# A change to a kernel

A Trainium2 kernel in raw Bass. Each change is traced through the code before it is run; then its result is given, and at the end why.

## The inputs

From the reference program:

~~~python
kernel_name = 'mk_decoder_postln_d2_seqx_r8_daa6f8'
~~~

The reference program's inputs, by name, type and shape:

~~~text
x: float32 [64, 64, 128]
ctx_1024: float32 [64, 64, 128]
mask_BxS2_bk0: bool [64, 64]
L0_attn_Wq: float32 [128, 128]
L0_attn_bq: float32 [128]
L0_attn_Wk: float32 [128, 128]
L0_attn_bk: float32 [128]
L0_attn_Wv: float32 [128, 128]
L0_attn_bv: float32 [128]
L0_attn_Wo: float32 [128, 128]
L0_attn_bo: float32 [128]
L0_attn_rel_bias: float32 [16, 257]
L0_xattn_Wq: float32 [128, 128]
L0_xattn_Wk: float32 [128, 128]
L0_xattn_Wv: float32 [128, 128]
L0_xattn_Wo: float32 [128, 128]
L0_ffn_Ws1: float32 [128, 64]
L0_ffn_Ws2: float32 [64, 128]
L0_ffn_W1: float32 [8, 128, 64]
L0_ffn_W2: float32 [8, 64, 128]
L0_ffn_Wr: float32 [128, 8]
L1_attn_proj_mat: float32 [8, 128]
L1_attn_Wq: float32 [128, 128]
L1_attn_bq: float32 [128]
L1_attn_Wk: float32 [128, 128]
L1_attn_bk: float32 [128]
L1_attn_Wv: float32 [128, 128]
L1_attn_bv: float32 [128]
L1_attn_Wo: float32 [128, 128]
L1_attn_bo: float32 [128]
L1_xattn_g1: float32 [128]
L1_xattn_b1: float32 [128]
L1_xattn_g2: float32 [128]
L1_xattn_b2: float32 [128]
L1_xattn_Wq: float32 [128, 1024]
L1_xattn_Wkv: float32 [128, 2048]
L1_xattn_Wout: float32 [1024, 128]
L1_ffn_norm1_w: float32 [128]
L1_ffn_w1: float32 [512, 128]
L1_ffn_act_scale: float32 [1]
L1_ffn_act_bias: float32 [1]
L1_ffn_norm2_w: float32 [512]
L1_ffn_w2: float32 [128, 512]
~~~

## The kernel

This version passes the check below. Parts that the changes do not touch are left out, as marked.

~~~python
from contextlib import ExitStack
import numpy as np
import concourse.bass as bass
from concourse import mybir
F32 = mybir.dt.float32
BF16 = mybir.dt.bfloat16
I32 = mybir.dt.int32
ALU = mybir.AluOpType
ACT = mybir.ActivationFunctionType
AX = mybir.AxisListType
P = 128
S = 64
B = 64
H = 16
DH = 8
NT = B * S // P
# ... lines 17 to 32 left out
def columns(widths):
    at, where = 0, {}
    for name, width in widths.items():
        where[name] = (at, at + width)
        at += width
    return where, at
# ... lines 39 to 44 left out
class Chain:
    def __init__(self, eng, sem, i, per):
        self.eng, self.sem, self.at, self.n = eng, sem, Count(i, per), 0
    def __call__(self, ins):
        self.n += 1
        ins.then_inc(self.sem, 1)
        self.eng.wait_ge(self.sem, self.at(self.n))
class Norm:
    def __init__(self, sb):
        self.sums, self.stats, self.moments = sb("sums", [P, T, P]), sb("stats", [P, T, 6]), sb("mom", [P, T, 2])
def residual_group(nc, c, norm, step, i, branch, x):
    step(nc.vector.tensor_tensor(norm.sums[:, :, :], branch, x, ALU.add))
    for t in range(T):
        last = nc.vector.bn_stats(norm.stats[:, t, :], norm.sums[:, t, :])
    step(last)
    nc.vector.tensor_scalar(c["stream"][:, bass.ds(i * T, T), :], norm.sums[:, :, :], 1.0, None, ALU.mult)
    for t in range(T):
        last = nc.vector.bn_aggr(norm.moments[:, t, :], norm.stats[:, t, :])
# ... lines 63 to 66 left out
def self_and_cross_attention_phase(nc, ctx, c, name):
    sb = lambda n, shape, dt=F32: ctx.enter_context(nc.sbuf_tensor(n, shape, dt))
    sem = lambda n: c["sem"](n)
    w, k = c["w"], c["const"]
    stream, moments, rstd, ps = c["stream"], c["moments"], c["rstd"], c["psum"]
# ... lines 72 to 93 left out
    a = {n: sem("a_" + n) for n in (shared + "scores softened based").split()}
    s = {n: sem("c_" + n) for n in (shared + "ctx_in0 ctx_in1 ctx_in2 staged ctx_stats ctx_measured cT_sb roped q16 qx rough").split()}
    variances, roots, inverses = sem("ac_variances"), sem("ac_roots"), sem("ac_inverses")
    with nc.Block() as block:
        @block.sync
        def _(sp):
            c["load_rest"](sp)
            for d in range(D):
                if d >= CTX_RING:
                    sp.wait_ge(s["xT_ps"], d - CTX_RING + 1)
                    sp.wait_ge(s["ctx_stats"], d - CTX_RING + 1)
                sp.dma_start(cs[:, d % CTX_RING, :, :], c["ctx"][:, 2 * d:2 * d + 2, :]).then_inc(s[f"ctx_in{d % CTX_RING}"], 16)
        @block.tensor
        def _(pe):
# ... lines 108 to 128 left out
            def a_scores(n):
# ... lines 130 to 134 left out
                for b in range(2):
                    for half in range(2):
                        rows = slice(half * S, half * S + S)
                        last = nc.tensor.matmul(ps[b * S:(b + 1) * S, half, :], a_QT[rows, d % 2, t * P + b * S:t * P + (b + 1) * S],
# ... lines 139 to 184 left out
            def rough(n):
# ... lines 186 to 192 left out
                for b in range(2):
                    for half in range(2):
                        rows = slice(half * S, half * S + S)
                        last = nc.tensor.matmul(ps[b * S:(b + 1) * S, half, :], QT16[rows, d % DUOS, t * P + b * S:t * P + (b + 1) * S],
                                                KX[rows, n % 2, b, :, :], start=True, stop=True)
                last.then_inc(s["rough"], 1)
            def scores(n):
# ... lines 200 to 206 left out
                for b in range(2):
                    for e in range(2):
                        for half in range(2):
                            rows = slice(half * S, half * S + S)
                            out = ps[e * S:e * S + S, TURNED + half, :].rearrange("p (j b q) -> p b j q", b=2, q=S)[:, b, :, :]
# ... lines 212 to 303 left out
        def _(act):
# ... lines 305 to 310 left out
            def a_project_in(d):
# ... lines 312 to 315 left out
                nc.scalar.activation(a_KT[:, d % 2, :], ps[:, IN2, 0:W], ACT.Identity, bias=w("a_bk")).then_inc(a["proj_sb"], 1)
                nc.scalar.activation(a_QT[:, d % 2, :], ps[:, IN2, W:2 * W], ACT.Identity, bias=c["bq_scaled"][:, :],
# ... lines 318 to 339 left out
            def exponent(n, s, of, scale):
# ... lines 341 to 344 left out
                nc.scalar.activation(of["probT"][:, n % 2, :, :], turned, ACT.Exp, scale=scale).then_inc(s["pT_sb"], 1)
# ... lines 346 to 393 left out
        def _(dve):
            def a_values(d):
# ... lines 396 to 398 left out
                for par in range(2):
# ... lines 400 to 402 left out
                    last = nc.vector.tensor_tensor(A["V2"][rows, d % V_RING, :, :, par * DH:(par + 1) * DH], src,
                                                   bv.unsqueeze(1).to_broadcast([S, BD, PAIRS, DH]), ALU.add)
                last.then_inc(a["v_sb"], 1)
            def a_soften(n):
# ... lines 407 to 411 left out
                nc.vector.tensor_tensor(a_prob[:, n % 2, :, :], ps[:, 0:2, :].rearrange("p a (h q) -> p (a h) q", q=S),
                                        c["relbias"][:, :, :], ALU.add).then_inc(a["softened"], 1)
                dve.wait_ge(a["softened"], n + 1)
                nc.vector.tensor_reduce(A["top"][:, n % 2, :], a_prob[:, n % 2, :, :], AX.X, ALU.max, negate=True).then_inc(a["tops"], 1)
# ... lines 416 to 450 left out
            def row_tops(n):
# ... lines 452 to 454 left out
                nc.vector.tensor_reduce(C["top"][:, n % 2, :], ps[:, 0:2, :].rearrange("p a (h q) -> p (a h) q", q=S), AX.X, ALU.max, negate=True
# ... lines 456 to 468 left out
            def residual(d, s, ready):
# ... lines 470 to 473 left out
                nc.vector.tensor_tensor(x, ps[:, OUT, 0:W].rearrange("p (t d) -> p t d", d=P), x, ALU.add).then_inc(s["out_read"], 1)
# ... lines 475 to 491 left out
            def variance(tiles, s):
                dve.wait_ge(s["measured"], tiles.stop)
                nc.vector.tensor_scalar(rstd[:, tiles], moments[:, tiles, 1], LN_EPS, None, ALU.add).then_inc(variances, 1)
# ... lines 495 to 580 left out
        def _(pool):
# ... lines 582 to 590 left out
            def with_bias(d):
                pool.wait_ge(a["xT_ps"], d + 1)
                nc.gpsimd.tensor_tensor(stream[:, 2 * d:2 * d + 2, :], stream[:, 2 * d:2 * d + 2, :],
                                        w("a_bo").unsqueeze(1).to_broadcast([P, 2, P]), ALU.add).then_inc(a["based"], 1)
            def queries_and_keys(d):
# ... lines 596 to 602 left out
                nc.gpsimd.tensor_tensor(QT[:, d % DUOS, :], ropes[:, 0, :], ropes[:, 1, :], ALU.add).then_inc(s["proj_sb"], 1)
                nc.gpsimd.tensor_tensor(KT[:, d % DUOS, :], ropes[:, 2, :], ropes[:, 3, :], ALU.add).then_inc(s["proj_sb"], 1)
# ... lines 605 to 621 left out
def experts_and_fourier_phase(nc, ctx, c, name):
    sb = lambda n, shape, dt=F32: ctx.enter_context(nc.sbuf_tensor(f"{name}_{n}", shape, dt))
    s = {n: c["sem"](f"{name}_{n}") for n in (
        "consts lifted staged based xT_ps xT_sb k_ps k_sb v_ps v_sb q_ps q_sb z_ps reduced rounded wrapped feats kv_ps kv_sb kvT_ps kvT_sb o_ps o_sb "
        "y_ps kept steps out_read mats_in ab_ps ab_sb mask_in ctx_in var root scales var2 root2 masked latents latent_steps0 latent_steps1").split()}
    e = {n: c["sem"](f"e_{n}") for n in (
        "staged xT_ps xT_sb logits_ps logits_read gap expgap router_steps barred up relued hidden lowered out_read measured "
        "variances roots inverses").split()}
    w, ps = c["w"], c["psum"]
# ... lines 631 to 670 left out
    logits, best, chosen = (room[:, at:at + T * E].rearrange("p (t e) -> p t e", e=E) for at in (3072, 3104, 3136))
# ... lines 672 to 695 left out
    with nc.Block() as block:
        @block.sync
        def _(sp):
            sp.dma_start(mats, c["l_mats"]).then_inc(s["mats_in"], 16)
            sp.dma_start(c["l_mask"][:, :], c["mask"]).then_inc(s["mask_in"], 16)
            sp.wait_ge(s["q_ps"], G)
            sp.dma_start(craw, c["ctx"][:, 0:2, :]).then_inc(s["ctx_in"], 16)
        @block.tensor
        def _(pe):
# ... lines 705 to 814 left out
            def latent_products(r):
# ... lines 816 to 821 left out
                for h in range(8 * (r % 2), 8 * (r % 2) + 8):
                    par = h % 2
                    rows = slice(par * S, par * S + S)
                    at = (h % 8 // 2) * P
                    last = nc.tensor.matmul(ps[:, 6 + par, at:at + P], mats[rows, of, h // 2, :], mats[rows, of + 1, h // 2, :],
# ... lines 827 to 855 left out
            def combine(g):
# ... lines 857 to 859 left out
                for t in range(T):
                    for q in range(Q4):
                        for half in range(2):
                            at = ((t % 2 * 2 + half) * Q4 + q) * P
                            toks = slice(t * P + half * S, t * P + half * S + S)
                            last = nc.tensor.matmul(ps[half * S:half * S + S, 6, t * P:(t + 1) * P], oT[:, q, toks], w("f_wo")[:, at:at + P],
# ... lines 866 to 918 left out
        def _(act):
# ... lines 920 to 928 left out
            def exponent(g):
                act.wait_ge(e["gap"], g + 1)
                nc.scalar.activation(gap, gap, ACT.Exp).then_inc(e["expgap"], 1)
# ... lines 932 to 945 left out
            def features(N):
# ... lines 947 to 967 left out
                nc.scalar.activation(cos, view(wrap[:, N % RING, :]), ACT.Sin, bias=half_pi[:, :], scale=-TWO_PI).then_inc(s["feats"], 1)
            def lift(N):
                act.wait_ge(s["z_ps"], N + 1)
                nc.scalar.activation(lifted[:, lifts_before(N) % 2, :], angles_at(N), ACT.Copy, bias=MAGIC).then_inc(s["lifted"], 1)
# ... lines 972 to 1044 left out
        def _(dve):
# ... lines 1046 to 1061 left out
            def bars(g):
                dve.wait_ge(e["expgap"], g + 1)
                nc.vector.tensor_scalar(gap, gap, 1.0, None, ALU.add).then_inc(e["router_steps"], 1)
# ... lines 1065 to 1074 left out
            def e_residual(g):
# ... lines 1076 to 1078 left out
                nc.vector.tensor_tensor(x, ps[:, OUT + g % 2, :].rearrange("p (t d) -> p t d", d=P), x, ALU.add).then_inc(e["out_read"], 1)
# ... lines 1080 to 1089 left out
            def variance(tiles):
                nc.vector.tensor_scalar(rstd[:, tiles], moments[:, tiles, 1], LN_EPS, None, ALU.add).then_inc(e["variances"], 1)
# ... lines 1092 to 1099 left out
            def keys(g):
                dve.wait_ge(s["k_ps"], g + 1)
                nc.vector.tensor_scalar(kT[:, :], ps[:, k_bank(g), :], turn_scale, kb[:, :], ALU.mult, ALU.add).then_inc(s["k_sb"], 1)
            def values(g):
                dve.wait_ge(s["v_ps"], g + 1)
                for n in range(4):
                    odd, b = divmod(n, 2)
                    half = slice(b * S, (b + 1) * S)
                    v = ps[half, x_bank(g), :].rearrange("p (a o h d) -> p o a h d", o=2, h=H, d=DH)[:, odd, :, :, :]
                    last = nc.vector.scalar_tensor_tensor(
                        vS[half, odd, :, :, n * DH:(n + 1) * DH], v, 1.0 / M,
                        vb[half, :].rearrange("p (h d) -> p h d", d=DH).unsqueeze(1).to_broadcast([S, T // 2, H, DH]), ALU.mult, ALU.add)
                last.then_inc(s["v_sb"], 1)
            def queries(g):
                dve.wait_ge(s["q_ps"], g + 1)
                nc.vector.tensor_scalar(qT[:, :], ps[:, k_bank(g), :], turn_scale, qb[:, :], ALU.mult, ALU.add).then_inc(s["q_sb"], 1)
            def reduce_(N):
# ... lines 1117 to 1120 left out
                else:
                    dve.wait_ge(s["z_ps"], N + 1)
                    nc.vector.tensor_scalar(whole[:, :], z, MAGIC, MAGIC, ALU.add, ALU.subtract).then_inc(s["rounded"], 1)
# ... lines 1124 to 1134 left out
            def residual(g):
# ... lines 1136 to 1138 left out
                nc.vector.tensor_tensor(x, ps[:, 6, :].rearrange("p (t d) -> p t d", d=P), x, ALU.add).then_inc(s["out_read"], 1)
# ... lines 1140 to 1142 left out
                last.then_inc(s["steps"], 1)
                dve.wait_ge(s["steps"], g + 1)
# ... lines 1145 to 1147 left out
            def variances():
                dve.wait_ge(s["mask_in"], 16)
                nc.vector.tensor_scalar(keep[:, :], c["l_mask"][:, 0:NT], 1.0, None, ALU.mult)
                nc.vector.tensor_scalar(drop[:, :], c["l_mask"][:, 0:NT], -1.0, 1.0, ALU.mult, ALU.add).then_inc(s["masked"], 1)
                dve.wait_ge(s["kept"], G - 1)
                nc.vector.tensor_scalar(c["rstd"][:, 0:MEASURED], c["moments"][:, 0:MEASURED, 1], LN_EPS, None, ALU.add)
                nc.vector.tensor_scalar(rstdc[:, :], c["ctx_moments"][:, :, 1], LN_EPS, None, ALU.add).then_inc(s["var"], 1)
            def scales():
# ... lines 1156 to 1164 left out
                nc.vector.tensor_scalar(rstd2[:, 0:MEASURED], rstd2[:, 0:MEASURED], LN_EPS, None, ALU.add).then_inc(s["var2"], 1)
# ... lines 1166 to 1174 left out
            def first_latents():
# ... lines 1176 to 1182 left out
                nc.vector.tensor_tensor(lat[:, :, :], gx[:, 0, :, :], wide(w("l_b2")), ALU.add).then_inc(s["latent_steps0"], 1)
# ... lines 1184 to 1231 left out
                            values(g + 1)
                        if n == KEYS + 7:
                            queries(g + 1)
                if g >= 1 and n == 4:
                    residual(g - 1)
        @block.gpsimd
        def _(pool):
            nc.gpsimd.tensor_tensor(projX[:, :, :], w("f_proj").unsqueeze(1).to_broadcast([P, H, M]),
                                    c["const"]("headmask").unsqueeze(2).to_broadcast([P, H, M]), ALU.mult).then_inc(s["consts"], 1)
            for g in range(G):
                if g >= 1:
                    pool.wait_ge(s["xT_ps"], g)
                    pool.wait_ge(s["based"], g)
                if (g + 1) * T > LATE.start:
                    pool.wait_ge(e["inverses"], 3)
                if g >= 1:
                    for t in range(T):
                        tile = g * T + t
                        last = nc.gpsimd.tensor_scalar(xs[:, t, :], c["stream"][:, tile, :], c["moments"][:, tile, 0:1],
                                                       c["rstd"][:, tile:tile + 1], ALU.subtract, ALU.mult)
                    last.then_inc(s["staged"], 1)
                pool.wait_ge(s["staged"], g + 1)
                nc.gpsimd.tensor_tensor(c["stream"][:, g * T:(g + 1) * T, :], xs[:, :, :],
                                        w("f_bo").unsqueeze(1).to_broadcast([P, T, P]), ALU.add).then_inc(s["based"], 1)
            pool.wait_ge(s["latents"], 1)
            nc.gpsimd.tensor_tensor(gx[:, 1, :, :], cx[:, :, :], wide(w("l_g1")), ALU.mult).then_inc(s["latent_steps1"], 1)
            pool.wait_ge(s["latent_steps1"], 1)
            nc.gpsimd.tensor_tensor(cx[:, :, :], gx[:, 1, :, :], wide(w("l_b1")), ALU.add).then_inc(s["latent_steps1"], 1)
            pool.wait_ge(s["latent_steps1"], 2)
            pool.wait_ge(s["masked"], 1)
            nc.gpsimd.tensor_tensor(gx[:, 1, :, :], cx[:, :, :], first_two(keep), ALU.mult).then_inc(s["latent_steps1"], 1)
            pool.wait_ge(s["latent_steps1"], 3)
            pool.wait_ge(s["latent_steps0"], 4)
            nc.gpsimd.tensor_tensor(cx[:, :, :], gx[:, 0, :, :], gx[:, 1, :, :], ALU.add)
def latents_bitlinear_phase(nc, ctx, c, name, out):
    sb = lambda n, shape, dt=F32: ctx.enter_context(nc.sbuf_tensor(f"{name}_{n}", shape, dt))
    s = {n: c["sem"](f"{name}_{n}") for n in (
# ... lines 1269 to 1275 stand in the diff
    out = out.rearrange("(n k) s d -> (k s) n d", k=2)
    QB = 4
    Q = B // QB
    TQ = 2
    HID = 512
    HC = HID // P
    MAGIC = 1.5 * 2.0 ** 23
    EPS_NORM, EPS_Q = 1e-8, 1e-5
    rstd2, rstdc, keep, drop, bias = c["l_rstd2"], c["l_rstdc"], c["l_keep"], c["l_drop"], sb("bias", [P, B])
    LATE = slice((G - 1) * T, NT)
    A, N = c["l_A"], c["l_N"]
    mask = c["l_mask"]
    mags, wscale = sb("mags", [P, 2]), sb("wscale", [P, 2])
    ones32 = sb("ones32", [P, P])
    wq, wmean, eps = sb("wq", [P, 2, HID], BF16), sb("wmean", [P, 2]), sb("eps", [P, 1])
    raw = [w("b_w1"), w("b_w2")]
    craw, lat, cx = sb("craw", [P, 2, TQ, P]), c["l_lat"], c["l_cx"]
    gx = sb("gx", [P, 2, TQ, P])
    XT, XT16 = sb("XT", [P, 3, QB, 2, S]), sb("XT16", [P, 3, QB, 2, S], BF16)
# ... lines 1295 to 1301 stand in the diff
    yT = sb("yT", [P, TQ * P])
    stats, mom1, mom3 = sb("stats", [P, TQ, 6]), sb("mom1", [P, TQ, 2]), sb("mom3", [P, TQ, 2])
    roots = sb("roots", [P, 2, TQ])
    xn, xi, xiT = sb("xn", [P, TQ, P]), sb("xi", [P, TQ, P], BF16), sb("xiT", [P, TQ * P], BF16)
    amax, xscale, deq = sb("amax", [P, TQ]), sb("xscale", [P, TQ]), sb("deq", [P, TQ])
    r, hh, hn = sb("r", [P, TQ, HID]), sb("hh", [P, TQ, HID]), sb("hn", [P, TQ, HID])
    ss2, amax2, hscale, deq2 = sb("ss2", [P, TQ]), sb("amax2", [P, TQ]), sb("hscale", [P, TQ]), sb("deq2", [P, TQ])
    hi, hiT = sb("hi", [P, TQ, HID], BF16), sb("hiT", [P, TQ, HID], BF16)
    z3, std3, normed = sb("z3", [P, TQ, P]), sb("std3", [P, TQ]), sb("normed", [P, 2, TQ, P])
    FIRST, LAST = -9, B + 26
    RO, SC, GA, SU, YB = 0, 2, 4, 6, 7
    def job(step, first):
        n, rest = divmod(step - first, QB)
        return n if rest == 0 and 0 <= n < Q else None
    def chunk(step, first):
        n, k = divmod(step - first, QB)
        return (n, k) if 0 <= n < Q else (None, None)
    def heads_at(q, k):
        return GA if q == 0 and k % 2 == 1 else RO
    with nc.Block() as block:
        @block.sync
        def _(sp):
            def context_in(q):
                if q >= 3:
                    sp.wait_ge(s["scaled"], q - 1)
                sp.dma_start(craw[:, q % 2, :, :], c["ctx"][:, TQ * q:TQ * q + TQ, :]).then_inc(s[f"ctx_in{q % 2}"], 16)
            def spread(p):
                sp.wait_ge(s["recip"], p + 1)
                if p >= 2:
# ... lines 1331 to 1338 stand in the diff
            context_in(1)
            context_in(2)
            for i in range(FIRST, LAST):
                if i % 2 == 0 and 0 <= i - 2 < B:
                    spread((i - 2) // 2)
                if job(i, -16) is not None and job(i, -16) >= 3:
                    context_in(job(i, -16))
                if job(i, 26) is not None:
                    store(job(i, 26))
            for n in range(2):
                sp.wait_ge(s[f"stored{n}"], 16 * Q // 2)
        @block.tensor
        def _(pe):
            def banks_free(i):
                if job(i - 1, -6) is not None:
                    pe.wait_ge(s["XT_sb"], job(i - 1, -6) + 1)
                if job(i - 1, 0) is not None:
                    pe.wait_ge(s["X_sb"], job(i - 1, 0) + 1)
                if job(i - 1, 10) is not None:
                    pe.wait_ge(s["out_read"], job(i - 1, 10) + 1)
                if job(i - 1, 15) is not None:
                    pe.wait_ge(s["r_sb"], TQ * (job(i - 1, 15) + 1))
                if job(i - 1, 21) is not None:
                    pe.wait_ge(s["hiT_sb"], TQ * (job(i - 1, 21) + 1))
            def scores(b):
                q, k = divmod(b, QB)
                if b >= 1:
                    pe.wait_ge(s["exped"], b)
                pe.wait_ge(s["th_sb"], QB * (q + 1))
                for n in range(2):
                    nc.tensor.matmul(ps[:, SC + n, :], XT[:, q % 3, k, :, :], th[:, q % 2, k, 8 * n:8 * n + 8, :], start=True, stop=False)
            def shift(b):
                pe.wait_ge(s["top"], b + 1)
                for j in range(PAIRS):
                    last = nc.tensor.matmul(ps[:, SC + j // 4, (j % 4) * P:(j % 4 + 1) * P],
                                            top[:, b % 4, j:j + 1].to_broadcast([P, P]), ident16[:, :], start=False, stop=(j % 4 == 3))
                last.then_inc(s["scores"], 1)
            def heads(q, k):
                at = heads_at(q, k)
                if q >= 1:
                    pe.wait_ge(s["th_sb"], QB * q + k)
                elif k >= 2:
                    pe.wait_ge(s["th_sb"], k - 1)
                pe.wait_ge(s["XT_sb"], q + 1)
                for j in range(QB):
                    last = nc.tensor.matmul(ps[:, at + j // 2, (j % 2) * 256:(j % 2 + 1) * 256], A[:, QB * k + j, :], XT[:, q % 3, :, 1, :],
                                            start=True, stop=True)
                last.then_inc(s["th_ps"], 1)
            def gather(b):
                q, k = divmod(b, QB)
                pe.wait_ge(s["X_sb"], q + 1)
                pe.wait_ge(s["exped"], b + 1)
# ... lines 1391 to 1406 stand in the diff
                    pe.wait_ge(s["staged"], q)
                for t in range(TQ):
                    nc.tensor.transpose(ps[:, SC + 1, t * P:(t + 1) * P], lat[:, t, :], ident)
                for t in range(TQ):
                    last = nc.tensor.transpose(ps[:, SC + 1, 256 + t * P:256 + (t + 1) * P], cx[:, t, :], ident)
                last.then_inc(s["latT_ps"], 1)
            def keys_back(q):
                pe.wait_ge(s["XT_sb"], q + 1)
                for b in range(QB):
                    last = nc.tensor.transpose(ps[:, SC, b * P:(b + 1) * P], XT[:, q % 3, b, :, :], ident)
                last.then_inc(s["X_ps"], 1)
            def combine(q, k):
                if q == 0 and k == 0:
                    pe.wait_ge(s["wsteps"], 1)
                if k == 0:
                    pe.wait_ge(s["px_sb"], QB * q + QB)
                    if q >= 1:
                        pe.wait_ge(s["yT_sb"], q)
                for h in range(QB * k, QB * k + QB):
                    last = nc.tensor.matmul(ps[:, YB, 0:256], N[:, h, :], px[:, q % 2, h, :, :], start=(h == 0), stop=(h == H - 1))
                if k == QB - 1:
                    last.then_inc(s["y_ps"], 1)
            def turn_back(q):
                pe.wait_ge(s["yT_sb"], q + 1)
                for t in range(TQ):
                    last = nc.tensor.transpose(ps[:, SC, t * P:(t + 1) * P], yT[:, t * P:(t + 1) * P], ident)
                last.then_inc(s["yt_ps"], 1)
            def rough(b):
                q, k = divmod(b, QB)
                pe.wait_ge(s["th_sb"], QB * (q + 1))
                pe.wait_ge(s["XT16"], q + 1)
                for j in range(PAIRS):
                    last = nc.tensor.matmul(ps[:, RO + j // 4, (j % 4) * P:(j % 4 + 1) * P], th16[:, q % 2, k, 2 * j:2 * j + 2, :],
                                            XT16[:, q % 3, k, :, :], start=True, stop=True)
                last.then_inc(s["rough"], 1)
            def tokens_turned(q):
                pe.wait_ge(s["x_ready"], q + 1)
                for t in range(TQ):
                    last = nc.tensor.matmul(ps[:, SU, t * P:(t + 1) * P], xi[:, t, :], ident16[:, :], start=True, stop=True)
                last.then_inc(s["x_ps"], 1)
            def hidden(q):
# ... lines 1448 to 1450 left out
                for t in range(TQ):
                    nc.tensor.matmul(ps[:, SC + t, :], xiT[:, t * P:(t + 1) * P], wq[:, 0, :], start=True, stop=True).then_inc(s["h_ps"], 1)
            def hidden_turned(q):
                pe.wait_ge(s["q_ready"], q + 1)
                for t in range(TQ):
                    for n in range(HC):
                        last = nc.tensor.matmul(ps[:, SC + t, n * P:(n + 1) * P], hi[:, t, n * P:(n + 1) * P], ident16[:, :],
                                                start=True, stop=True)
                    last.then_inc(s["q_ps"], 1)
            def down(q):
                pe.wait_ge(s["hiT_sb"], TQ * (q + 1))
                for t in range(TQ):
                    for n in range(HC):
                        last = nc.tensor.matmul(ps[:, SU, t * P:(t + 1) * P], hiT[:, t, n * P:(n + 1) * P], wq[:, 1, n * P:(n + 1) * P],
                                                start=(n == 0), stop=(n == HC - 1))
                last.then_inc(s["d_ps"], 1)
            for i in range(FIRST, LAST):
                if i == -6:
                    pe.wait_ge(s["mags"], 1)
                    nc.tensor.matmul(ps[:, YB, 0:2], ones32[:, :], mags[:, :], start=True, stop=True).then_inc(s["mag_ps"], 1)
                banks_free(i)
                if 0 <= i < B:
# ... lines 1473 to 1477 left out
                if job(i, 13) is not None:
                    pairs = min(max(0, (i - 2) // 2 + 1), B // 2)
                    pe.wait_ge(s["sums_read"], pairs)
                    tokens_turned(job(i, 13))
                if 0 <= i - 2 < B:
                    gather(i - 2)
                if i % 2 == 1 and 0 <= i < B:
                    if job(i, 13) is not None:
                        pe.wait_ge(s["xiT_sb"], job(i, 13) + 1)
                    if job(i - 1, 22) is not None:
                        pe.wait_ge(s["d_read"], job(i - 1, 22) + 1)
                    sums((i - 1) // 2)
                if 0 <= i < B:
                    pe.wait_ge(s["exped"], i + 1)
                if job(i, -6) is not None:
                    columns_in(job(i, -6))
                if job(i, 0) is not None:
                    keys_back(job(i, 0))
                if job(i, 10) is not None:
                    turn_back(job(i, 10))
                if job(i, 15) is not None:
                    hidden(job(i, 15))
                if job(i, 21) is not None:
                    hidden_turned(job(i, 21))
                if job(i, 22) is not None:
                    pe.wait_ge(s["sums_read"], min(i // 2, B // 2))
                    if job(i - 1, 13) is not None or job(i - 9, 13) is not None:
                        pe.wait_ge(s["xiT_sb"], min(Q, (i - 13) // QB + 1))
                    down(job(i, 22))
                q, k = chunk(i, 6)
                if q is not None:
                    combine(q, k)
                if 0 <= i + 1 < B:
                    q, k = chunk(i, -5)
                    if q is not None:
                        pe.wait_ge(s["th_sb"], QB * q + k + 1)
                    rough(i + 1)
        @block.scalar
        def _(act):
            def exponent(b):
# ... lines 1518 to 1527 stand in the diff
                nc.scalar.copy(th[:, q % 2, :, QB * k:QB * k + QB, :].rearrange("p b h s -> p h b s"),
                               ps[:, at:at + 2, :].rearrange("p a (h b s) -> p (a h) b s", h=2, b=QB))
                if q >= 2:
                    act.wait_ge(s["rough"], QB * (q - 1))
                nc.scalar.copy(th16[:, q % 2, :, QB * k:QB * k + QB, :].rearrange("p b h s -> p h b s"),
                               ps[:, at:at + 2, :].rearrange("p a (h b s) -> p (a h) b s", h=2, b=QB)).then_inc(s["th_sb"], 1)
            def keep_columns(q):
                act.wait_ge(s["latT_ps"], q + 1)
                nc.scalar.copy(XT[:, q % 3, :, 1, :], ps[:, SC + 1, 0:256].rearrange("p (b s) -> p b s", s=S))
                nc.scalar.copy(XT[:, q % 3, :, 0, :], ps[:, SC + 1, 256:512].rearrange("p (b s) -> p b s", s=S)).then_inc(s["XT_sb"], 1)
                act.wait_ge(s["XT_sb"], q + 1)
                nc.scalar.copy(XT16[:, q % 3, :, :, :], XT[:, q % 3, :, :, :]).then_inc(s["XT16"], 1)
            def keep_keys(q):
                act.wait_ge(s["X_ps"], q + 1)
                nc.scalar.copy(X[:, q % 2, :, :], ps[:, SC, :].rearrange("p (b d) -> p b d", d=P)).then_inc(s["X_sb"], 1)
            def keep_y(q):
                act.wait_ge(s["y_ps"], q + 1)
                if q >= 1:
                    act.wait_ge(s["yt_ps"], q)
                nc.scalar.copy(yT[:, :], ps[:, YB, 0:256]).then_inc(s["yT_sb"], 1)
            def tokens_turned(q):
                act.wait_ge(s["x_ps"], q + 1)
                nc.scalar.copy(xiT[:, :], ps[:, SU, 0:256]).then_inc(s["xiT_sb"], 1)
            def activate(q):
                act.wait_ge(s["deq1"], q + 1)
                if q == 0:
                    act.wait_ge(s["wsteps"], 5)
                if q >= 1:
                    act.wait_ge(s["ss2"], q)
                for t in range(TQ):
                    act.wait_ge(s["h_ps"], TQ * q + t + 1)
                    nc.scalar.activation(r[:, t, :], ps[:, SC + t, :], ACT.Relu, scale=deq[:, t:t + 1]).then_inc(s["r_sb"], 1)
                act.wait_ge(s["r_sb"], TQ * q + TQ)
                nc.scalar.activation(r[:, :, :], r[:, :, :], ACT.Square).then_inc(s["squared"], 1)
            def measure(q):
                act.wait_ge(s["hh"], q + 1)
                for t in range(TQ):
                    last = nc.scalar.activation(r[:, t, :], hh[:, t, :], ACT.Square, accum_out=ss2[:, t:t + 1])
                last.then_inc(s["ss2"], 1)
            def roots_of(q1, q2, q3):
# ... lines 1568 to 1570 left out
                if q2 is not None:
                    act.wait_ge(s["ss2"], q2 + 1)
                    nc.scalar.activation(ss2[:, :], ss2[:, :], ACT.Sqrt, bias=eps[:, :], scale=1.0 / HID).then_inc(s["root2b"], 1)
                if q3 is not None:
                    act.wait_ge(s["var3"], q3 + 1)
                    nc.scalar.activation(std3[:, :], std3[:, :], ACT.Sqrt).then_inc(s["root3"], 1)
            def hidden_turned(q):
                for t in range(TQ):
                    act.wait_ge(s["q_ps"], TQ * q + t + 1)
                    nc.scalar.copy(hiT[:, t, :], ps[:, SC + t, :]).then_inc(s["hiT_sb"], 1)
# ... lines 1581 to 1584 left out
            for i in range(FIRST, LAST):
                if 0 <= i < B:
# ... lines 1587 to 1607 left out
        def _(dve):
            count = [0]
            def step(ins):
                count[0] += 1
                ins.then_inc(s["steps"], 1)
                dve.wait_ge(s["steps"], count[0])
# ... lines 1614 to 1628 left out
            def row_tops(b):
# ... lines 1630 to 1632 left out
                nc.vector.tensor_reduce(top[:, b % 4, :], ps[:, RO:RO + 2, :].rearrange("p a (j n) -> p (a j) n", n=P), AX.X, ALU.max,
                                        negate=True).then_inc(s["top"], 1)
            def invert(p):
                dve.wait_ge(s["sums"], p + 1)
                if p >= 2:
                    for n in range(2):
                        dve.wait_ge(s[f"share{n}{p % 2}"], 128 * (p // 2))
                nc.vector.transpose(turned[:, :], ps[:, SU, :]).then_inc(s["sums_read"], 1)
                dve.wait_ge(s["sums_read"], p + 1)
                step(nc.vector.reciprocal(small[:, :], turned[:, :].rearrange("p (j n) -> p j n", n=32)[:, :, 0]))
                nc.vector.transpose(recip[:, p % 2, :], small[:, :].unsqueeze(2).to_broadcast([P, 16, 32])).then_inc(s["recip"], 1)
            def divide(b):
                q, k = divmod(b, QB)
                dve.wait_ge(s["px_ps"], b + 1)
                dve.wait_ge(s[f"share{b % 2}{b // 2 % 2}"], 128 * (b // 4 + 1))
                if k == 0 and q >= 2:
                    dve.wait_ge(s["y_ps"], q - 1)
                nc.vector.tensor_tensor(px[:, q % 2, :, k, :], ps[:, GA:GA + 2, :].rearrange("p a (h s) -> p (a h) s", s=S),
                                        share[:, (b // 2) % 2, b % 2, :, :].rearrange("p a (h s) -> p (a h) s", s=S),
                                        ALU.mult).then_inc(s["px_sb"], 1)
            def residual(q):
                x = stream[:, TQ * q:TQ * q + TQ, :]
                dve.wait_ge(s["yt_ps"], q + 1)
                nc.vector.tensor_tensor(x, ps[:, SC, 0:256].rearrange("p (t d) -> p t d", d=P), x, ALU.add).then_inc(s["out_read"], 1)
            def residual_moments(q):
# ... lines 1658 to 1664 left out
                step(nc.vector.tensor_scalar(roots[:, 0, :], mom1[:, :, 1], LN_EPS, None, ALU.add))
                step(nc.vector.reciprocal(roots[:, 1, :], roots[:, 0, :]))
                step(nc.vector.tensor_tensor(roots[:, 1, :], roots[:, 1, :], mom1[:, :, 1], ALU.mult))
                nc.vector.tensor_scalar(roots[:, 1, :], roots[:, 1, :], EPS_NORM, None, ALU.add).then_inc(s["var1"], 1)
            def quantise(values, to, scales, biggest, inverse):
# ... lines 1670 to 1674 left out
                for t in range(TQ):
                    last = nc.vector.tensor_scalar(values[:, t, :], values[:, t, :], scales[:, t:t + 1], MAGIC, ALU.mult, ALU.add)
                step(last)
                return nc.vector.tensor_scalar(to[:, :, :], values[:, :, :], MAGIC, 127.0, ALU.subtract, ALU.min)
            def tokens(q):
# ... lines 1680 to 1688 left out
                step(nc.vector.tensor_reduce(amax[:, :], xn[:, :, :], AX.X, ALU.max, apply_absolute_value=True))
# ... lines 1690 to 1696 left out
            def scaled_hidden(q):
# ... lines 1698 to 1701 left out
                nc.vector.tensor_scalar(hh[:, :, :], r[:, :, :], w("b_as"), w("b_ab"), ALU.mult, ALU.add).then_inc(s["hh"], 1)
            def hidden_biggest(q):
                dve.wait_ge(s["hn"], q + 1)
                step(nc.vector.tensor_reduce(amax2[:, :], hn[:, :, :], AX.X, ALU.max, apply_absolute_value=True))
# ... lines 1706 to 1712 left out
            def down_read(q):
                dve.wait_ge(s["d_ps"], q + 1)
                if q >= 1:
                    dve.wait_ge(s["normed"], q)
                for t in range(TQ):
                    last = nc.vector.scalar_tensor_tensor(z3[:, t, :], ps[:, SU, t * P:(t + 1) * P], deq2[:, t:t + 1],
                                                          stream[:, TQ * q + t, :], ALU.mult, ALU.add)
                last.then_inc(s["d_read"], 1)
            def down_moments(q):
                dve.wait_ge(s["d_read"], q + 1)
                for t in range(TQ):
                    last = nc.vector.bn_stats(stats[:, t, :], z3[:, t, :])
                step(last)
                for t in range(TQ):
                    last = nc.vector.bn_aggr(mom3[:, t, :], stats[:, t, :])
                step(last)
                nc.vector.tensor_scalar(std3[:, :], mom3[:, :, 1], LN_EPS, None, ALU.add).then_inc(s["var3"], 1)
            def normalise(q):
                dve.wait_ge(s["root3"], q + 1)
                step(nc.vector.reciprocal(std3[:, :], std3[:, :]))
                if q >= 2:
                    dve.wait_ge(s[f"stored{q % 2}"], 16 * (q // 2))
                for t in range(TQ):
                    last = nc.vector.tensor_scalar(normed[:, q % 2, t, :], z3[:, t, :], mom3[:, t, 0:1], std3[:, t:t + 1],
                                                   ALU.subtract, ALU.mult)
                last.then_inc(s["normed"], 1)
            def late_scales():
                nc.vector.tensor_scalar(rstd[:, LATE], moments[:, LATE, 1], LN_EPS, None, ALU.add).then_inc(s["stats2"], 1)
                nc.vector.tensor_scalar(bias[:, :], mask[:, NT:NT + B], 1e30, 1e30, ALU.mult, ALU.subtract).then_inc(s["masked"], 1)
                dve.wait_ge(s["root2"], 1)
                nc.vector.reciprocal(rstd[:, LATE], rstd[:, LATE]).then_inc(s["prep"], 1)
                dve.wait_ge(s["prep"], 1)
                nc.vector.tensor_tensor(rstd2[:, LATE], moments[:, LATE, 1], rstd[:, LATE], ALU.mult).then_inc(s["prep"], 1)
                dve.wait_ge(s["prep"], 2)
                nc.vector.tensor_tensor(rstd2[:, LATE], rstd2[:, LATE], rstd[:, LATE], ALU.mult).then_inc(s["prep"], 1)
                dve.wait_ge(s["prep"], 3)
                nc.vector.tensor_scalar(rstd2[:, LATE], rstd2[:, LATE], LN_EPS, None, ALU.add).then_inc(s["stats2"], 1)
                dve.wait_ge(s["root2"], 2)
                nc.vector.reciprocal(rstd2[:, LATE], rstd2[:, LATE]).then_inc(s["prep"], 1)
# ... lines 1752 to 1757 stand in the diff
                for n in range(2):
                    last = nc.vector.tensor_reduce(mags[:, n:n + 1], raw[n], AX.X, ALU.add, apply_absolute_value=True)
                last.then_inc(s["mags"], 1)
            def weights_quantised():
                dve.wait_ge(s["mag_ps"], 1)
                nc.vector.tensor_scalar(wmean[:, :], ps[:, YB, 0:2], 1.0 / (P * HID), EPS_Q, ALU.mult, ALU.max).then_inc(s["wsteps"], 1)
                dve.wait_ge(s["wsteps"], 1)
                nc.vector.reciprocal(wscale[:, :], wmean[:, :]).then_inc(s["wsteps"], 1)
                dve.wait_ge(s["wsteps"], 2)
                for n in range(2):
                    last = nc.vector.tensor_scalar(r[:, n, :], raw[n], wscale[:, n:n + 1], None, ALU.mult)
                last.then_inc(s["wsteps"], 1)
                dve.wait_ge(s["wsteps"], 3)
                nc.vector.tensor_scalar(r[:, :, :], r[:, :, :], MAGIC, MAGIC, ALU.add, ALU.subtract).then_inc(s["wsteps"], 1)
                dve.wait_ge(s["wsteps"], 4)
                nc.vector.tensor_scalar(wq[:, :, :], r[:, :, :], -1.0, 1.0, ALU.max, ALU.min).then_inc(s["wsteps"], 1)
            late_scales()
# ... lines 1775 to 1780 stand in the diff
                    row_tops(i)
                if job(i, 12) is not None:
                    tokens(job(i, 12))
                if job(i, 20) is not None:
                    hidden_biggest(job(i, 20))
                if job(i, 21) is not None:
                    hidden_quantised(job(i, 21))
                if job(i, 26) is not None:
                    normalise(job(i, 26))
                if job(i, 11) is not None:
                    residual_moments(job(i, 11))
                if job(i, 23) is not None:
# ... lines 1793 to 1798 stand in the diff
                    invert((i - 1) // 2)
                if job(i, 12) is not None:
                    tokens_quantised(job(i, 12))
                if job(i, 17) is not None:
                    scaled_hidden(job(i, 17))
                if job(i, 10) is not None:
                    residual(job(i, 10))
                if job(i, 22) is not None:
                    down_read(job(i, 22))
        @block.gpsimd
        def _(pool):
            wide = lambda a: a.unsqueeze(1).to_broadcast([P, TQ, P])
            group = lambda a, q: a[:, TQ * q:TQ * q + TQ].unsqueeze(2).to_broadcast([P, TQ, P])
            def prepare(q):
                pool.wait_ge(s["scaled"], q + 1)
                nc.gpsimd.tensor_tensor(gx[:, 0, :, :], lat[:, :, :], wide(w("l_g2")), ALU.mult)
                nc.gpsimd.tensor_tensor(gx[:, 1, :, :], cx[:, :, :], wide(w("l_g1")), ALU.mult).then_inc(s["prep0"], 1)
                pool.wait_ge(s["prep0"], q)
                nc.gpsimd.tensor_tensor(lat[:, :, :], gx[:, 0, :, :], wide(w("l_b2")), ALU.add)
                nc.gpsimd.tensor_tensor(cx[:, :, :], gx[:, 1, :, :], wide(w("l_b1")), ALU.add).then_inc(s["prep1"], 1)
                pool.wait_ge(s["prep1"], q)
                nc.gpsimd.tensor_tensor(gx[:, 0, :, :], cx[:, :, :], group(keep, q), ALU.mult)
                nc.gpsimd.tensor_tensor(gx[:, 1, :, :], lat[:, :, :], group(drop, q), ALU.mult).then_inc(s["prep2"], 1)
                pool.wait_ge(s["prep2"], q)
                nc.gpsimd.tensor_tensor(cx[:, :, :], gx[:, 0, :, :], gx[:, 1, :, :], ALU.add).then_inc(s["staged"], 1)
            def normed_hidden(q):
                pool.wait_ge(s["hh"], q + 1)
                if q >= 1:
                    pool.wait_ge(s["q_ready"], q)
                nc.gpsimd.tensor_tensor(hn[:, :, :], hh[:, :, :], w("b_n2").unsqueeze(1).to_broadcast([P, TQ, HID]), ALU.mult
                                        ).then_inc(s["hn"], 1)
            for i in range(FIRST, LAST):
                if job(i, -8) is not None and job(i, -8) >= 1:
                    prepare(job(i, -8))
                if job(i, 18) is not None:
                    normed_hidden(job(i, 18))
def build(nc, ins, out):
    where_w, n_w = columns(WEIGHTS)
# ... lines 1837 to 1839 left out
    with ExitStack() as ctx:
        sb = lambda n, shape, dt=F32: ctx.enter_context(nc.sbuf_tensor(n, shape, dt))
# ... lines 1842 to 1853 left out
        c = {
# ... lines 1855 to 1860 left out
            "l_lat": sb("l_lat", [P, 2, P]), "l_cx": sb("l_cx", [P, 2, P]), "l_mask": sb("l_mask", [P, NT + B], mybir.dt.uint8),
# ... lines 1862 to 1866 left out
        def load_rest(sp):
            x = ins["x"].rearrange("(n k) s d -> (k s) n d", k=2)
            sp.dma_start(c["stream"][:, FIRST_TILES + NEXT_TILES:NT, :], x[:, FIRST_TILES + NEXT_TILES:NT, :]).then_inc(c["x_rest"], 16)
            sp.dma_start(early[:, n_first:n_early], ins["weights"][:, n_first:n_early]).then_inc(loaded_rest, 16)
            sp.dma_start(late[:, :], ins["weights"][:, n_early:n_w]).then_inc(loaded_rest, 16)
# ... lines 1872 to 1879 left out
        with nc.Block() as block:
            @block.sync
            def _(sp):
                x = ins["x"].rearrange("(n k) s d -> (k s) n d", k=2)
                sp.dma_start(c["stream"][:, 0:FIRST_TILES, :], x[:, 0:FIRST_TILES, :]).then_inc(loaded, 16)
                sp.dma_start(early[:, 0:n_first], ins["weights"][:, 0:n_first]).then_inc(loaded, 16)
                sp.dma_start(c["stream"][:, FIRST_TILES:FIRST_TILES + NEXT_TILES, :],
# ... lines 1887 to 1908 left out
def laid_out(inp):
# ... lines 1910 to 1943 left out
    mask = np.concatenate([m.reshape(NT, P).T, np.concatenate([m.T, np.ones((S, B), bool)])], 1)
# ... lines 1945 to 1959 left out
def kernel(**inputs):
# ... lines 1961 to 1965 left out
    out = nc.dram_tensor("out", (B, S, P), F32, kind="ExternalOutput").ap()
    build(nc, ins, out)
    return run_bass_kernel_spmd(nc, [{f"in_{n}": a for n, a in arrays.items()}], core_ids=[0]).results[0]["out"]
~~~

## The check

Each version is built for the chip and then run in the instruction-level simulator with its race detector on. The run must end, and the outputs must be finite and agree with the reference within bounds. A version can fail by a data race, a semaphore race, a deadlock, NaN or inf, wrong values, a read of memory that it has not written, or a refusal by the build. The simulator fills memory that was never written with NaN and refuses most reads of bytes that still belong to an earlier tile.

## Change 1, to the kernel above

~~~diff
--- before.py
+++ after.py
@@ -1269,7 +1269,7 @@
         "masked stats2 root2 prep mags mag_ps wsteps quant "
         "ctx_in0 ctx_in1 scaled prep0 prep1 prep2 staged latT_ps XT_sb XT16 X_ps X_sb th_ps th_sb rough top scores exped sums sums_read recip share00 share01 share10 share11 "
         "px_ps px_sb y_ps yT_sb yt_ps out_read var1 root1 x_ready x_ps xiT_sb deq1 h_ps r_sb squared hh ss2 root2b hn q_ready q_ps hiT_sb "
-        "d_ps d_read var3 root3 normed stored0 stored1 steps asteps").split()}
+        "d_ps d_read var3 root3 normed stored0 stored1 steps asteps folded sides").split()}
     w, ps = c["w"], c["psum"]
     stream, moments, rstd, momc = c["stream"], c["moments"], c["rstd"], c["ctx_moments"]
     ident, ident16 = c["const"]("ident"), c["ident16"]
@@ -1295,7 +1295,8 @@
     X = sb("X", [P, 2, QB, P])
     th, th16 = sb("th", [P, 2, QB, H, S]), sb("th16", [P, 2, QB, H, S], BF16)
     top = sb("top", [P, 4, PAIRS], BF16)
-    prob = sb("prob", [P, 4, 2, 512])
+    prob = sb("prob", [P, 3, 2, 512])
+    half, sides = sb("half", [P, 2, 512]), sb("sides", [P, 64])
     recip, turned, small = sb("recip", [P, 2, 512]), sb("turned", [P, 512]), sb("small", [P, 16])
     share = sb("share", [P, 2, 2, 2, 512])
     px = sb("px", [P, 2, H, QB, S])
@@ -1331,8 +1332,8 @@
                     sp.wait_ge(s["px_sb"], 2 * p - 2)
                 for n in range(4):
                     for m in range(4):
-                        sp.dma_start(share[32 * m:32 * m + 32, p % 2, n // 2, n % 2, :], recip[32 * n:32 * n + 32, p % 2, :]
-                                     ).then_inc(s[f"share{n // 2}{p % 2}"], 16)
+                        sp.dma_start(share[32 * m:32 * m + 32, p % 2, n % 2, n // 2, :], recip[32 * n:32 * n + 32, p % 2, :]
+                                     ).then_inc(s[f"share{n % 2}{p % 2}"], 16)
             def store(q):
                 sp.wait_ge(s["normed"], q + 1)
                 sp.dma_start(out[:, TQ * q:TQ * q + TQ, :], normed[:, q % 2, :, :]).then_inc(s[f"stored{q % 2}"], 16)
@@ -1391,16 +1392,16 @@
                 if b >= 1:
                     pe.wait_ge(s["px_sb"], b)
                 for n in range(2):
-                    last = nc.tensor.matmul(ps[:, GA + n, :], X[:, q % 2, k, :], prob[:, b % 4, n, :], start=True, stop=True)
+                    last = nc.tensor.matmul(ps[:, GA + n, :], X[:, q % 2, k, :], prob[:, b % 3, n, :], start=True, stop=True)
                 last.then_inc(s["px_ps"], 1)
             def sums(p):
-                pe.wait_ge(s["exped"], 2 * p + 2)
+                pe.wait_ge(s["folded"], 2 * p + 2)
+                if p == 0:
+                    pe.wait_ge(s["sides"], 2)
                 if p >= 1:
                     pe.wait_ge(s["sums_read"], p)
-                for b in range(2):
-                    for n in range(2):
-                        at = 32 * (2 * b + n)
-                        last = nc.tensor.matmul(ps[at:at + 32, SU, :], ones32[:, 0:32], prob[:, (2 * p + b) % 4, n, :], start=True, stop=True)
+                for n in range(2):
+                    last = nc.tensor.matmul(ps[64 * n:64 * n + 64, SU, :], sides[:, :], half[:, n, :], start=True, stop=True)
                 last.then_inc(s["sums"], 1)
             def columns_in(q):
                 if q >= 1:
@@ -1518,10 +1519,10 @@
                 act.wait_ge(s["scores"], b + 1)
                 if b == 0:
                     act.wait_ge(s["masked"], 1)
-                if b >= 4:
-                    act.wait_ge(s["px_ps"], b - 3)
-                    act.wait_ge(s["sums"], b // 2 - 1)
-                nc.scalar.activation(prob[:, b % 4, :, :], ps[:, SC:SC + 2, :], ACT.Exp, bias=bias[:, b:b + 1]).then_inc(s["exped"], 1)
+                if b >= 3:
+                    act.wait_ge(s["px_ps"], b - 2)
+                    act.wait_ge(s["folded"], b - 2)
+                nc.scalar.activation(prob[:, b % 3, :, :], ps[:, SC:SC + 2, :], ACT.Exp, bias=bias[:, b:b + 1]).then_inc(s["exped"], 1)
             def keep_heads(q, k):
                 act.wait_ge(s["th_ps"], QB * q + k + 1)
                 at = heads_at(q, k)
@@ -1752,6 +1753,18 @@
                 dve.wait_ge(s["prep"], 4)
                 nc.vector.tensor_tensor(rstd2[:, LATE], rstd2[:, LATE], rstd[:, LATE], ALU.mult).then_inc(s["prep"], 1)
                 dve.wait_ge(s["prep"], 5)
+            def fold(b):
+                dve.wait_ge(s["exped"], b + 1)
+                if b >= 2 and b % 2 == 0:
+                    dve.wait_ge(s["sums"], b // 2)
+                at = b % 2 * S
+                nc.vector.tensor_tensor(half[at:at + S, :, :], prob[0:S, b % 3, :, :], prob[S:P, b % 3, :, :], ALU.add
+                                        ).then_inc(s["folded"], 1)
+            def sides_made():
+                nc.vector.memset(sides[:, :], 0.0).then_inc(s["sides"], 1)
+                dve.wait_ge(s["sides"], 1)
+                nc.vector.memset(sides[0:S, 0:32], 1.0)
+                nc.vector.memset(sides[S:P, 32:64], 1.0).then_inc(s["sides"], 1)
             def weights_measured():
                 nc.vector.memset(ones32[:, :], 1.0)
                 nc.vector.memset(eps[:, :], EPS_NORM)
@@ -1775,6 +1788,7 @@
             for i in range(FIRST, LAST):
                 if i == -7:
                     weights_measured()
+                    sides_made()
                 if i == -3:
                     weights_quantised()
                 if 0 <= i < B:
@@ -1793,6 +1807,8 @@
                     down_moments(job(i, 23))
                 if job(i, -9) is not None:
                     prepare(job(i, -9))
+                if 0 <= i < B:
+                    fold(i)
                 if 0 <= i - 2 < B:
                     divide(i - 2)
                 if i % 2 == 1 and 0 <= i < B:
~~~

### Trace

1. Hunks in order.
 - Semaphores `folded` and `sides` are added.
 - `prob` goes from 4 slots to 3. SBUF `half` [P,2,512] and `sides` [P,64] are added.
 - `spread` swaps the roles of `n // 2` and `n % 2` in the `share` index and the `share` semaphore.
 - `gather` reads `prob[:, b % 3, n, :]`.
 - `sums` waits on `folded` and on `sides`, and issues two matmuls of 64 columns into bank SU = 6.
 - `exponent` writes slot b % 3 and waits on `px_ps` and `folded` from b = 3.
 - The vector queue gains `fold` and `sides_made`, with calls at i == -7 and at each 0 <= i < B before `divide`.

2. Space. `prob` shrinks by 1 x 2 x 512 x 4 = 4096 bytes per partition, `half` adds 4096 and `sides` adds 256. Net growth is 256 bytes; the total cannot be formed from the printed lines, and the growth is small.

3. Ring of `prob`. Does exponent(3) overwrite slot 0 too early? Its readers are gather(0) and fold(0). `act.wait_ge(s["px_ps"], b - 2)` gives px_ps >= 1, which is gather(0), and `folded` >= 1 is fold(0). For b = 30 the values are 28 and 28, meaning gather(27) and fold(27), and 27 % 3 = 0 = 30 % 3. For b = 63 both are 61, covering b = 60. The removed `sums` wait guarded the old direct read of `prob` by `sums`, which no longer exists. The ring is guarded.

4. Progress of that ring. The tensor queue issues gather(b-3) in trip b-1, ahead of scores and shift of later trips; it needs px_sb >= b-3, so divide(b-4), issued on the vector queue in trip b-2. fold(b-3) is in trip b-3. The `px_ps` and `folded` waits of exponent(b) therefore point only to earlier trips.

5. The wait cycle between `fold`, `sums` and `invert`. At i = 0, fold(0) waits exped >= 1, which follows row_tops(0), shift(0) and exponent(0). At i = 1, the tensor queue reaches sums(0) and waits folded >= 2. The vector queue issues row_tops(1), then fold(1) (exped >= 2, from shift(1) issued before sums(0)), and only then invert(0), which waits sums >= 1. At i = 2, fold(2) waits sums >= 1, already issued. At i = 63, fold(63) precedes invert(31). No cycle appears among these. The tail jobs put normalise, tokens and the like ahead of fold on the vector queue; their producers on the scalar queue are partly left out (lines 1587 to 1607), so that part is not fully traceable, though the tensor work printed for those stages belongs to earlier trips or comes before `sums`.

6. Reuse of `half`. fold(2) writes partitions 0 to 63 and waits sums >= 1, after which both matmuls of pair 0 are complete, since the increment hangs on the last matmul and matmuls complete in order. fold(3) writes partitions 64 to 127 later in the same queue, behind that wait. sums(1) waits folded >= 4. The accesses are ordered.

7. Values of the sums. `sides[0:S, 0:32]` is 1 and `sides[S:P, 32:64]` is 1, the rest 0. The matmul `ps[64 * n:64 * n + 64, SU, :]` then yields rows 64n to 64n+31 = sum of `half[0:64, n]` (even batch) and rows 64n+32 to 64n+63 = sum for the odd batch. Rows are at 32 * (2n + b), previously 32 * (2b + n). The new spread reads recip block n' = 2 * half + batch and writes `share[..., p % 2, n' % 2, n' // 2, :]`, which is batch then half. The divide of batch b reads `share[:, (b // 2) % 2, b % 2]`. Layouts agree. Semaphore share{batch}{p%2} gets 2 x 4 DMAs x 16 = 128 per pair, matching `128 * (b // 4 + 1)`.

8. `sides` bytes. The first memset increments to 1, `dve.wait_ge(s["sides"], 1)` orders the overwrites, the last memset raises it to 2, and sums(0) waits for 2. The middle memset has no increment of its own but sits ahead of the incrementing one on an in-order queue. `ones32` is still written and still read by the mags matmul.

9. Operand legality of the new matmul: `sides` and `half` are both fp32 over 128 partitions, output [64, 512] fp32 is one bank, start partitions 0 and 64. These are permitted tile positions.

10. Operand legality of the new vector instruction: `nc.vector.tensor_tensor(half[at:at + S, :, :], prob[0:S, b % 3, :, :], prob[S:P, b % 3, :, :], ALU.add)`. With S = 64, in0 starts at partition 0 and in1 at partition 64. Both are SBUF tensors allocated by `sb`. Is an addition across start partitions allowed? The Trainium skill's page "VectorE: DVE Perf Modes" says the compiler back end compares the start partitions of the SBUF inputs of a `tensor_tensor` and refuses the instruction with NCC_IBIR297 when they differ. 0 and 64 differ for every b from 0 to 63, so all 64 folds are in the refused form. The output partition `at` does not rescue it, since the comparison concerns inputs.

11. Does any other two-input instruction escape this through PSUM? `divide` reads one input from `ps` and one from SBUF, and `residual` does the same, so they are not a comparable form. `fold` has no PSUM input, since `prob` is written by the scalar engine into SBUF. Even past the build, the same page describes such an instruction as an A in its hang rule: start quadrants 0 and 2, exposed to a later vector instruction whose second SBUF read lies in quadrant 2.

12. Weighing. Sums, layout, ring and counts hold as far as printed. The certain fault is the pair of SBUF inputs in `fold` with start partitions 0 and 64. It is met at the build, before any simulated step, on every schedule. The forecast is a refusal by the build; the partly unseen scalar order is a much weaker possibility behind it.

Verdict before the run: the build refuses it (chance of passing: 8 in 100).

### Result

The version failed with a data race.

~~~text
RaceCondition: Serialization hazard (Vector (DVE) instruction with SBUF inputs in different quadrants then Vector (DVE) read through the second SBUF read interface): the earlier instruction is DVE instruction #1353 and engine DVE is only synchronized with DVE instructions through #1352 when the current instruction issues; the earlier instruction's two SBUF tensor inputs start in different quadrants (groups of 32 partitions), the current one has two SBUF tensor inputs or may run in a two-port perf mode (trn2: and reads a quadrant of the earlier one's second input), and the engine does not wait until it is empty before any instruction after the earlier one, the current one included: it can hang.
Earlier instruction:
I-17776 : DVE TensorTensor wait:S[l_sums]>=1 out=[dt.float32@l_half_set:[[1024, 64], [1, 1024]]] in=[dt.float32@l_prob_set+2048:[[3072, 64], [1, 1024]], dt.float32@l_prob_set+198656:[[3072, 64], [1, 1024]]] op=AluOpType.add  update:S[l_folded]++1
Current instruction:
I-17784 : DVE TensorScalarPtr wait:S[l_latT_ps]>=3 out=[dt.float32@l_lat_set:[[256, 128], [1, 128]]] in=[dt.float32@stream_set+768:[[4096, 128], [1, 128]], dt.float32@moments_set+12:[[64, 128], [1, 1]], dt.float32@l_rstd2_set+6:[[32, 128], [1, 1]]] op0=AluOpType.subtract reverse0=False op1=AluOpType.mult reverse1=False apply_transpose=False is_tensor_scalar_addr=False is_scalar_tensor_tensor=False is_tensor_tensor_scan=False negate_second_output=False 
~~~

## Trying a fix

Step 11 found it. DVE #1353 is `fold(2)`, waiting `l_sums` >= 1: its prob inputs, offsets 2048 and 198656 = 64 x 3072 + 2048, start at partitions 0 and 64. The exposed current instruction waits `l_latT_ps` >= 3. Splitting `fold` removes the form itself.

~~~diff
--- before.py
+++ after.py
@@ -1759,6 +1759,7 @@
                     dve.wait_ge(s["sums"], b // 2)
                 at = b % 2 * S
-                nc.vector.tensor_tensor(half[at:at + S, :, :], prob[0:S, b % 3, :, :], prob[S:P, b % 3, :, :], ALU.add
-                                        ).then_inc(s["folded"], 1)
+                own, other = slice(at, at + S), slice(S - at, P - at)
+                step(nc.vector.tensor_copy(half[own, :, :], prob[other, b % 3, :, :]))
+                nc.vector.tensor_tensor(half[own, :, :], half[own, :, :], prob[own, b % 3, :, :], ALU.add).then_inc(s["folded"], 1)
             def sides_made():
                 nc.vector.memset(sides[:, :], 0.0).then_inc(s["sides"], 1)
~~~

The copy has one input, and both inputs of the add start at partition 0 for even b or 64 for odd b, so neither instruction is of the hanging form. `step` orders the copy before the add, and `folded` still follows both reads of `prob`. No space is added; `steps` gains 64 counts, a small risk if a left-out line waits on absolute counts. A fault hidden later in the run weighs more. Chance of passing: 87 in 100.

The patched version passed the check.

The run confirms that the split `fold` passes the whole check; the patched version was not run on a chip. The patch cures the fault: no printed instruction keeps two SBUF inputs that start in different quadrants, so the form that NCC_IBIR297 names is gone too. It gives up the single addition per batch: each fold is now a copy, a wait and an add. The two matmuls per pair stay, and the printed lines show no other place to mend.

## Why change 1 failed

`fold(2)` takes partitions 64 to 127 of `prob` as its second input, and the current instruction, which may run in a two-port mode, reads all 128 partitions, so the two reads share quadrants. The rule is that of the Trainium skill's "VectorE: DVE Perf Modes": such a pair can hang unless a wait on the first, a drain or a held instruction intervenes. After an even fold, the printed `divide` and `row_tops` wait on other engines, not on the fold. Before the change `sums` read `prob` by matmul, and no `fold` stood on the vector queue. A chip could hang, if the program reached one.

The trace in hindsight. Step 10 is right that every fold has the form that the page's NCC_IBIR297 names. Step 12 went wrong: "It is met at the build, before any simulated step, on every schedule". It took that refusal as a certainty for this check. The failing version came back with a race, not a refusal.

Step 11 held the real cause, "an A in its hang rule", but left it as an aside. It sought no second instruction and did not apply the held rule. Printed code would have advanced it: `fold` waits only before its add. For odd b, the output at partition 64 changes the write quadrant, so a next instruction writing SBUF at quadrant 0 is held. For even b, the first input and the output leave the start quadrants that the held rule compares at 0. At i = 3, `prepare(job(i, -9))` stands ahead of `fold(i)`. The body of that `prepare` is left out, so its exact form comes from the message. The space, ring, layout and count steps stand.

To carry over. When a change adds a Vector instruction whose two SBUF inputs start in different quadrants, follow that queue until a wait on it, a drain or a held instruction, and look for a read through the second SBUF interface, two-port modes included, that shares a quadrant with the added instruction's second input.
